# A change to a kernel

A Trainium2 kernel in Tile for eight cores. Each change is traced through the code before it is run; then its result is given, and at the end why.

## The inputs

From the reference program:

~~~python
kernel_name = 'mk_decoder_preln_d1_seqx_r4_d85932'
~~~

The reference program's inputs, by name, type and shape, before any split over the cores:

~~~text
x: bfloat16 [4, 512, 256]
ctx_1024: bfloat16 [4, 64, 256]
L0_attn_query_proj: bfloat16 [16, 16, 256]
L0_attn_key_proj: bfloat16 [16, 16, 256]
L0_attn_value_proj: bfloat16 [16, 64, 256]
L0_attn_output_proj: bfloat16 [256, 16, 64]
L0_xattn_fm_w: bfloat16 [16, 16]
L0_xattn_fm_b: bfloat16 [16]
L0_xattn_fc_w: bfloat16 [256, 512]
L0_xattn_fc_b: bfloat16 [256]
L0_ffn_W_r: bfloat16 [256, 256]
L0_ffn_W_k: bfloat16 [256, 256]
L0_ffn_W_v: bfloat16 [256, 256]
L0_ffn_mu_r: bfloat16 [256]
L0_ffn_mu_k: bfloat16 [256]
~~~

## The kernel

This version passes the check below.

~~~python
import ml_dtypes
import numpy as np
import concourse.bass as bass
from concourse import mybir
from concourse.libnrt import (
    PhysicalAddress,
    get_dma_mask_from_physical,
    logical_to_physical_core_id,
)
F = mybir.ActivationFunctionType
A = mybir.AluOpType
X = mybir.AxisListType.X
BF = mybir.dt.bfloat16
F32 = mybir.dt.float32
HF = mybir.dt.float16
POOL = mybir.EngineType.Pool
B_WO, B_FC, B_WV, B_RK, NB = 0, 8, 12, 14, 22
def input_shard_spec():
    ab = ("core_a", "core_b")
    every = ("core_a", "core_b", "hbm")
    return {
        "x": (ab, None, None),
        "ctx_1024": (ab, None, None),
        "L0_attn_query_proj": (None, "hbm", None),
        "L0_attn_key_proj": ("hbm", None, None),
        "L0_attn_value_proj": ("hbm", None, None),
        "L0_attn_output_proj": (every, None, None),
        "L0_xattn_fc_w": (every, None),
        "L0_ffn_W_r": (every, None),
        "L0_ffn_W_k": (every, None),
        "L0_ffn_W_v": (every, None),
    }
def _peer(arm, rank):
    lg = arm.logical - arm.logical % 8 + rank
    phys = logical_to_physical_core_id(lg % 128, arm.node_id_4, trn_type="TRN2")
    return PhysicalAddress.from_phys(phys), get_dma_mask_from_physical(arm.pa.phys, phys)
def _consts():
    c = np.zeros((128, 128 + 128 + 8 + 4 + 1), np.float32)
    i = np.arange(128)
    c[i, i] = 1.0
    c[:, 128:256] = i[:, None] // 16 == i[None, :] // 16
    c[:, 256:264] = i[:, None] // 16 == np.arange(8)[None, :]
    c[:, 264:268] = ((i[:, None] // 16) % 4 == np.arange(4)[None, :]) / 16.0
    c[:, 268] = np.where(i < 64, 1.0, -1.0)
    sel = np.zeros((128, 512), np.float32)
    for h in range(8):
        sel[h, 64 * h : 64 * h + 64] = -1.0
    return c.astype(ml_dtypes.bfloat16), sel.astype(ml_dtypes.bfloat16), np.eye(128, dtype=np.float16)
def kernel(tc, ins, outs):
    nc = tc.nc
    out = outs[0]
    cst_np, sel_np, idh_np = _consts()
    cst_d = nc.inline_tensor(cst_np, name="cst_tab")
    sel_d = nc.inline_tensor(sel_np, name="sel_tab")
    idh_d = nc.inline_tensor(idh_np, name="idh_tab")
    ALL = [list(range(8))]
    with (
        tc.sbuf_pool(name="w", bufs=1) as wp,
        tc.sbuf_pool(name="wk", bufs=2) as kp,
        tc.psum_pool(name="px", bufs=1) as px,
        tc.manual_schedule(),
    ):
        def T(shape, dt, name):
            return wp.tile(shape, dt, name=name)
        xn = T([128, 4, 256], BF, "xn")
        cst = T([128, 269], BF, "cst")
        idh_t = T([128, 128], HF, "idh")
        sel = T([128, 512], BF, "sel")
        wqk = T([128, 2, 256], BF, "wqk")
        wv = T([128, 4, 256], BF, "wv")
        wn = T([32, NB * 128], HF, "wn")
        wrk = T([32, 2, 256], HF, "wrk")
        mub = T([32, 2, 256], HF, "mub")
        fmw = T([16, 16], BF, "fmw")
        fmb_c = T([16, 1], BF, "fmb_c")
        fmb_r = T([1, 16], BF, "fmb_r")
        fcb = T([128, 256], BF, "fcb")
        one0 = T([128, 128], BF, "one0")
        mxT = T([128, 4, 128], BF, "mxT")
        mxp = T([128, 4, 128], BF, "mxp")
        ctx2 = T([128, 256], BF, "ctx2")
        xw = T([128, 2, 256], BF, "xw")
        g = T([128, 8, 2, 256], BF, "g")
        win = [T([128, 2, 256], HF, f"win{i}") for i in range(4)]
        all_w = T([128, 8, NB * 32], HF, "all_w")
        mine = T([128, NB * 32], HF, "mine")
        hrecv = T([128, 2], HF, "hrecv")
        hsend = T([128, 2], HF, "hsend")
        eps = T([128, 1], F32, "eps")
        ones = T([1, 128], BF, "ones")
        dum = T([128, 1], F32, "dum")
        zer = T([128, 512], BF, "zer")
        nc.vector.memset(fcb[:].bitcast(F32), 0.0)
        xr = ins["x"][0].rearrange("(t p) d -> p t d", p=128)
        nc.sync.dma_start(out=xn[:, 0:2, :], in_=xr[:, 0:2, :])
        nc.scalar.dma_start(out=xn[:, 2:4, :], in_=xr[:, 2:4, :])
        nc.sync.dma_start(out=cst[:], in_=cst_d[:, :])
        nc.scalar.dma_start(out=wqk[:, 1, :], in_=ins["L0_attn_key_proj"].rearrange("h k d -> (h k) d"))
        nc.sync.dma_start(out=wqk[:, 0, :], in_=ins["L0_attn_query_proj"].rearrange("k h d -> h k d"))
        nc.sync.dma_start(out=idh_t[:], in_=idh_d[:, :])
        nc.sync.dma_start(
            out=wv[:],
            in_=ins["L0_attn_value_proj"].rearrange("h v d -> (h v) d").rearrange("(t p) d -> p t d", p=128),
        )
        nc.gpsimd.dma_start(out=wn[:, 0:1024], in_=ins["L0_attn_output_proj"].rearrange("d h v -> d (h v)"))
        nc.gpsimd.dma_start(out=wn[:, 1024:1536], in_=ins["L0_xattn_fc_w"][:, :])
        nc.gpsimd.dma_start(out=wrk[:, 0, :], in_=ins["L0_ffn_W_r"][:, :])
        nc.gpsimd.dma_start(out=wrk[:, 1, :], in_=ins["L0_ffn_W_k"][:, :])
        nc.gpsimd.dma_start(
            out=mub[:, 0, :], in_=ins["L0_ffn_mu_r"].rearrange("(o p) -> o p", o=1).broadcast_to([32, 256])
        )
        nc.gpsimd.dma_start(
            out=mub[:, 1, :], in_=ins["L0_ffn_mu_k"].rearrange("(o p) -> o p", o=1).broadcast_to([32, 256])
        )
        nc.gpsimd.dma_start(out=wn[:, 1536:1792], in_=ins["L0_ffn_W_v"][:, :])
        nc.sync.dma_start(out=ctx2[0:64, :], in_=ins["ctx_1024"][0])
        nc.sync.dma_start(out=ctx2[64:128, :], in_=ins["ctx_1024"][0])
        nc.sync.dma_start(out=fmw[:], in_=ins["L0_xattn_fm_w"][:, :])
        nc.sync.dma_start(out=fmb_c[:], in_=ins["L0_xattn_fm_b"].rearrange("(p o) -> p o", o=1))
        nc.sync.dma_start(out=fmb_r[:], in_=ins["L0_xattn_fm_b"].rearrange("(o p) -> o p", o=1))
        nc.sync.dma_start(out=fcb[0:1, :], in_=ins["L0_xattn_fc_b"].rearrange("(o p) -> o p", o=1))
        nc.sync.dma_start(out=sel[:], in_=sel_d[:, :])
        pid = nc.sync.partition_id()
        half = pid & 1
        nc.sync.dma_start(out=xw[:], in_=ins["x"][0, bass.ds(half * 256, 256), :].rearrange("(t p) d -> p t d", p=128))
        ident = cst[:, 0:128]
        idh = idh_t[:]
        bmask = cst[:, 128:256]
        mk4 = cst[:, 264:268]
        nc.vector.memset(zer[:].bitcast(F32), 0.0)
        nc.vector.memset(eps[:], 1e-5)
        neg1 = T([128, 4], F32, "neg1")
        nc.vector.memset(neg1[:], -1.0)
        nc.scalar.activation(dum[:], eps[:], F.Abs_reciprocal_sqrt)
        nc.vector.memset(hrecv[:], 0.0)
        nc.vector.memset(ones[:], 1.0)
        vs = T([128, 8, 4, 2, 64], HF, "vs")
        for hi in range(2):
            nc.vector.memset(vs[:, hi::2, :, 1 - hi, :].bitcast(F32), 0.0)
        VB = T([128, 8, 2, 33], BF, "VB")
        cc_cm = tc.collective(
            replica_groups=ALL,
            shared_outs=[g[:], hrecv[:], all_w[:]] + [w_[:] for w_ in win],
            sems=8,
        )
        cc = cc_cm.__enter__()
        ps_cm = tc.psum_pool(name="ps", bufs=1)
        pp = ps_cm.__enter__()
        def S(shape=(128, 2, 512), dt=F32, name="s"):
            return pp.tile(list(shape), dt, name=name, tag="s", bufs=3)
        def O(shape=(128, 512), dt=F32, name="o"):
            return px.tile(list(shape), dt, name=name, tag="o", bufs=1)
        def PX(shape=(128, 512), dt=F32, name="o"):
            return px.tile(list(shape), dt, name=name, tag="x", bufs=1)
        def warm(n, dst, cols=512):
            for _ in range(n):
                nc.tensor.matmul(dst, zer[:, 0:128], zer[:, 0:cols])
        wt = PX(name="wt")
        warm(7, wt[:])
        mv = T([128, 4, 2], F32, "mv")
        rs = T([128, 4], F32, "rs")
        xh = T([128, 4, 256], HF, "xh")
        bn = T([128, 4, 6], F32, "bn")
        wqkT = T([128, 2, 2, 128], HF, "wqkT")
        wvT = T([128, 2, 512], HF, "wvT")
        xT = T([128, 2, 512], HF, "xT")
        def stats(t):
            nc.vector.bn_stats(bn[:, t, :], xn[:, t, :])
        def aggr(t):
            nc.vector.bn_aggr(mv[:, t, :], bn[:, t, :])
            nc.scalar.activation(rs[:, t : t + 1], mv[:, t, 1:2], F.Abs_reciprocal_sqrt, bias=eps[:])
        tpx = [S((128, 2, 256), HF, f"tpx{i}") for i in range(2)]
        def apply(t):
            nc.vector.tensor_scalar(
                xh[:, t, :], xn[:, t, :], mv[:, t, 0:1], rs[:, t : t + 1], op0=A.subtract, op1=A.mult
            )
        def tr_h(t):
            for b in range(2):
                nc.tensor.transpose(
                    tpx[t // 2][:, b, 128 * (t % 2) : 128 * (t % 2) + 128], xh[:, t, 128 * b : 128 * b + 128], idh
                )
        tpw = O((128, 2, 2, 128), BF, "tpw")
        for i in (1, 0):
            for b in range(2):
                nc.tensor.transpose(tpw[:, i, b, :], wqk[:, i, 128 * b : 128 * b + 128], ident)
        stats(0)
        stats(1)
        aggr(0)
        stats(2)
        aggr(1)
        stats(3)
        apply(0)
        tr_h(0)
        warm(1, wt[:])
        aggr(2)
        apply(1)
        tr_h(1)
        aggr(3)
        nc.scalar.copy(wqkT[:], tpw[:])
        nc.scalar.activation(dum[:], rs[:, 3:4], F.Exp, scale=-1.0)
        apply(2)
        tr_h(2)
        apply(3)
        def hmask(h, n=512):
            return cst[:, 256 + h : 257 + h].broadcast_to([128, n])
        qT = T([128, 512], HF, "qT")
        kT = T([128, 512], HF, "kT")
        kM = [T([128, 512], HF, f"kM{i}") for i in range(8)]
        pk_ = [O((128, 256), F32, "pk0"), S((128, 256), F32, "pk1")]
        pq_ = [PX((128, 256), F32, "pq0"), S((128, 256), F32, "pq1")]
        tpv = S((128, 2, 512), BF, "tpv")
        def proj(i, dst, hf):
            for b in range(2):
                nc.tensor.matmul(
                    dst, wqkT[:, i, b, :], xT[:, b, 256 * hf : 256 * hf + 256], start=b == 0, stop=b == 1
                )
        tr_h(3)
        warm(1, wt[:])
        nc.vector.tensor_copy(xT[:, :, 0:256], tpx[0][:])
        nc.vector.tensor_copy(xT[:, :, 256:512], tpx[1][:])
        proj(1, pk_[0][:], 0)
        proj(0, pq_[0][:], 0)
        proj(0, pq_[1][:], 1)
        proj(1, pk_[1][:], 1)
        for b in range(2):
            for r in range(4):
                nc.tensor.transpose(tpv[:, b, 128 * r : 128 * r + 128], wv[:, r, 128 * b : 128 * b + 128], ident)
        nc.vector.tensor_tensor(kM[0][:, 0:256], pk_[0][:], hmask(0, 256), op=A.mult)
        nc.vector.tensor_scalar(qT[:, 0:256], pq_[0][:], 0.25, None, op0=A.mult)
        nc.scalar.activation(qT[:, 256:512], pq_[1][:], F.Copy, scale=0.25)
        nc.vector.tensor_tensor(kM[0][:, 256:512], pk_[1][:], hmask(0, 256), op=A.mult)
        nc.vector.tensor_copy(wvT[:, 0, :], tpv[:, 0, :])
        for i in range(2):
            nc.scalar.copy(kT[:, 256 * i : 256 * i + 256], pk_[i][:])
        nc.scalar.copy(wvT[:, 1, :], tpv[:, 1, :])
        def emit_kM(h, parts=1):
            n = 512 // parts
            for i in range(parts):
                nc.gpsimd.tensor_tensor(kM[h][:, n * i : n * i + n], kT[:, n * i : n * i + n], hmask(h, n), op=A.mult)
        vN = T([128, 4, 8, 64], HF, "vN")
        def emit_v(t):
            vv = (PX if t % 2 else O)(name="vv")
            if t < 2:
                warm(2, vv[:])
            for b in range(2):
                nc.tensor.matmul(
                    vv[:], xT[:, b, 128 * t : 128 * t + 128], wvT[:, b, :], start=b == 0, stop=b == 1
                )
            dst = vN[:, t].rearrange("p h v -> p (h v)")
            (nc.vector.tensor_copy if t < 2 else nc.scalar.copy)(dst, vv[:])
        def wsl(blk):
            return all_w[:, :, 32 * blk : 32 * blk + 32]
        WK = T([128, 2, 2, 256], HF, "WK")
        def emit_w_fold():
            wab = wn[:, B_RK * 128 :].rearrange("p (a i c) -> p a i c", a=2, i=2)
            nc.gpsimd.tensor_tensor(wab[:, 0], wrk[:], mub[:], op=A.mult)
            nc.gpsimd.tensor_tensor(wab[:, 1], wrk[:], wab[:, 0], op=A.subtract)
            wvb = wn[:, B_WV * 128 : B_RK * 128]
            nc.gpsimd.tensor_scalar(wvb, wvb, 0.5, None, op0=A.mult)
        tws = {}
        def emit_w_pack0():
            tws["w"] = PX((128, NB, 32), HF, "tw")
            for j in range(NB):
                nc.tensor.transpose(tws["w"][:, j, :], wn[:, 128 * j : 128 * j + 128], idh[0:32, 0:32])
        def emit_w_pack1():
            nc.vector.tensor_copy(mine[:], tws["w"][:].rearrange("p a b -> p (a b)"))
            cc.remote_dma_broadcast_einops(all_w[:], mine[:], remote_sem=cc.sems[7], repeat="R p f -> S p R f")
        def emit_w_land():
            cc.wait_inc(cc.sems[7], 16, acquire=[all_w[:]])
            for ab in range(2):
                for c in range(2):
                    nc.gpsimd.tensor_copy(
                        WK[:, ab, c, :].rearrange("p (r j) -> p r j", r=8), wsl(B_RK + 4 * ab + 2 + c)
                    )
        B2 = T([128, 2, 2, 64], HF, "B2")
        bcol = T([128, 1], F32, "bcol")
        sgn = T([128, 1], F32, "sgn")
        KB = T([128, 4, 4, 64], BF, "KB")
        ctxT = T([128, 2, 128], HF, "ctxT")
        KT = T([128, 4, 64], BF, "KT")
        R16 = T([16, 8, 16], BF, "R16")
        FM = T([16, 8, 16], BF, "FM")
        br = T([128, 16, 16], BF, "br")
        def emit_ctx0():
            nc.gpsimd.tensor_copy(sgn[:], cst[:, 268:269])
            nc.gpsimd.tensor_copy(R16[:], ident[0:16, 0:16].unsqueeze(1).broadcast_to([16, 8, 16]))
            nc.gpsimd.tensor_copy(FM[:], fmw[:].unsqueeze(1).broadcast_to([16, 8, 16]))
            nc.gpsimd.tensor_copy(br[0:1], fmb_r[:].unsqueeze(1).broadcast_to([1, 16, 16]))
        def emit_ctx_t0():
            tws["c"] = PX((128, 2, 128), BF, "tw")
            for b in range(2):
                nc.tensor.transpose(tws["c"][:, b, :], ctx2[:, 128 * b : 128 * b + 128], ident)
        def emit_ctx_t1():
            nc.vector.tensor_copy(ctxT[:], tws["c"][:])
        def emit_ctx_b0():
            pc = tws["b"] = PX((128, 256), F32, "pc")
            r16 = R16[:].rearrange("p a b -> p (a b)")
            nc.tensor.matmul(pc[:, 0:128], FM[:].rearrange("p a b -> p (a b)"), r16)
            nc.tensor.matmul(pc[:, 128:129], r16, fmb_c[:])
        def emit_ctx_b1():
            pc = tws["b"]
            for s in range(2):
                nc.vector.scalar_tensor_tensor(
                    B2[:, :, s, :], pc[:, 0:128].rearrange("p (g e) -> p g e", g=2), 1.0 - 2 * s,
                    bmask.rearrange("p (g e) -> p g e", g=2), op0=A.mult, op1=A.mult,
                )
            nc.vector.tensor_tensor(bcol[:], pc[:, 128:129], sgn[:], op=A.mult)
        zs = T([128, 512], F32, "zs")
        def emit_ctx_z0():
            zc = tws["z"] = PX((128, 512), F32, "zc")
            for gq in range(4):
                nc.tensor.matmul(
                    zc[:, 256 + 64 * gq : 320 + 64 * gq], B2[:, gq % 2].rearrange("p s e -> p (s e)"),
                    ctxT[:, gq // 2, 0:64],
                )
            for b in range(2):
                zb = zc[:, 128 * b : 128 * b + 128]
                nc.tensor.matmul(zb, one0[:], br[:].rearrange("p a b -> p (a b)")[:, 0:128], start=True, stop=False)
                nc.tensor.matmul(
                    zb.rearrange("p (g e) -> p g e", g=2), ctxT[:, b, :], B2[:, :, 0, :], start=False, stop=True
                )
        def emit_ctx_z1():
            nc.vector.tensor_copy(zs[:], tws["z"][:])
        def emit_ctx_z2():
            zc = zs[:]
            nc.scalar.activation(KT[:].rearrange("p g k -> p (g k)"), zc[:, 256:512], F.Exp, bias=bcol[:])
            zv = zc[:, 0:256].rearrange("p (i h e) -> p i h e", i=8, h=2)
            for h in range(2):
                rows = slice(64 * h, 64 * h + 64)
                nc.scalar.activation(VB[rows, :, h, 0:16], zv[rows, :, h, :], F.Exp)
                nc.scalar.activation(VB[rows, :, h, 16:32], zv[rows, :, h, :], F.Exp, scale=-1.0)
        def emit_kb(gq):
            nc.gpsimd.tensor_tensor(
                KB[:, gq],
                KT[:, gq, :].unsqueeze(1).broadcast_to([128, 4, 64]),
                mk4.unsqueeze(2).broadcast_to([128, 4, 64]),
                op=A.mult,
            )
        sums = T([128, 8, 4], F32, "sums")
        rec = T([128, 8, 4], F32, "rec")
        nmx = T([128, 8, 4], F32, "nmx")
        E = [kp.tile([128, 4, 512], HF, name=f"E{i}", tag=f"E{i}", bufs=1) for i in range(3)]
        sc = {}
        def emit_S(gi):
            h, m2 = gi // 2, gi % 2
            if gi == 0:
                sc[gi] = [PX(name="sc")[:], O(name="sc")[:]]
            else:
                t = S(name="sc")
                sc[gi] = [t[:, 0, :], t[:, 1, :]]
                sc[gi, "t"] = t
            for j in range(2):
                m = 2 * m2 + j
                nc.tensor.matmul(sc[gi][j], kM[h][:, 128 * m : 128 * m + 128], qT[:])
        def emit_max(gi):
            h, m2 = gi // 2, gi % 2
            if gi == 0:
                for j in range(2):
                    nc.vector.tensor_reduce(nmx[:, h, j : j + 1], sc[gi][j], op=A.max, axis=X, negate=True)
            else:
                nc.vector.tensor_reduce(
                    nmx[:, h, 2 * m2 : 2 * m2 + 2], sc[gi, "t"][:], op=A.max, axis=X, negate=True
                )
        def emit_exp(gi):
            h, m2 = gi // 2, gi % 2
            for j in range(2):
                m = 2 * m2 + j
                nc.scalar.activation(
                    E[h % 3][:, m, :], sc[gi][j], F.Exp, bias=nmx[:, h, m : m + 1],
                    accum_out=sums[:, h, m : m + 1],
                )
        def emit_vs(h, eng, ms=slice(0, 4)):
            n = ms.stop - ms.start
            if h in (4, 5):
                nc.gpsimd.tensor_tensor(rec[:, h, ms], sums[:, h, ms], neg1[:], op=A.pow)
            else:
                nc.vector.reciprocal(rec[:, h, ms], sums[:, h, ms])
            eng.tensor_tensor(
                vs[:, h, ms, h % 2, :], vN[:, ms, h, :], rec[:, h, ms].unsqueeze(2).broadcast_to([128, n, 64]),
                op=A.mult,
            )
        po = [None]
        def emit_AV(h, ms=(0, 1, 2, 3), halves=(0, 1)):
            hi = h % 2
            if h < 6:
                if hi == 0 and ms[0] == 0:
                    po[0] = O(name="po")
                parts = [(po[0][:], slice(0, 512))]
            else:
                parts = []
                for i in halves:
                    if hi == 0 and ms[0] == 0:
                        po[0] = po[0] if i else {}
                        po[0][i] = S((128, 256), F32, "po")
                    parts.append((po[0][i][:], slice(256 * i, 256 * i + 256)))
            for m in ms:
                for p, sl in parts:
                    nc.tensor.matmul(
                        p, vs[:, h, m].rearrange("p a v -> p (a v)"), E[h % 3][:, m, sl],
                        start=hi == 0 and m == 0, stop=hi == 1 and m == 3,
                    )
        oTs = {}
        def emit_send(i):
            oT = kp.tile([128, 512], HF, name="oT")
            if i == 1:
                nc.scalar.copy(oT[:], po[0][:])
            elif i < 3:
                nc.vector.tensor_copy(oT[:], po[0][:])
            else:
                nc.vector.tensor_copy(oT[:, 0:256], po[0][0][:])
                nc.scalar.copy(oT[:, 256:512], po[0][1][:])
            oTs[i] = oT
        def emit_trig(i):
            oT = oTs[i]
            for arm in tc.SwitchCoreId([POOL]):
                me = arm.logical % 8
                q = me % 2
                pa, mask = _peer(arm, me ^ 1)
                assert mask == 0xFFFF
                cc.remote_dma_fused(
                    [
                        bass.RemoteDMATransfer(
                            dma_engine_mask=mk,
                            src=oT[:, 256 * hf : 256 * hf + 256],
                            dst=bass.Dst(win[i][:, q, :], rid=to.rid, pnc=to.pnc, write_sem=cc.sems[i].sem),
                        )
                        for mk, hf, to in ((0x00FF, 1 - q, pa), (0xFF00, q, arm.pa))
                    ]
                )
        def emit_recv(i):
            cc.wait_inc(cc.sems[i], 16, acquire=[win[i][:]])
        nc.gpsimd.memset(mxT[:], 0.0)
        nc.gpsimd.memset(mxp[:], 0.0)
        nc.gpsimd.memset(br[:], 0.0)
        nc.gpsimd.memset(one0[:], 0.0)
        nc.gpsimd.memset(one0[0:1, :], 1.0)
        nc.gpsimd.memset(VB[:], 0.0)
        nc.gpsimd.memset(VB[0:64, :, 0, 32:33], 1.0)
        nc.gpsimd.memset(VB[64:128, :, 1, 32:33], 1.0)
        emit_kM(1, 2)
        emit_kM(2)
        emit_w_fold()
        emit_kM(3)
        emit_S(0)
        emit_max(0)
        emit_S(1)
        emit_max(1)
        x1 = {}
        def emit_x1(t, pieces):
            if t not in x1:
                x1[t] = (PX if t == 1 else O)((128, 256), F32, f"x1{t}")
                nc.tensor.matmul(x1[t][:], ident, xw[:, t, :], start=True, stop=False, skip_group_check=True)
            for i in pieces:
                for q in range(2):
                    nc.tensor.matmul(
                        x1[t][:].rearrange("p (r j) -> p r j", r=8),
                        win[i][:, q, 128 * t : 128 * t + 128], wsl(B_WO + 4 * q + i),
                        start=False, stop=(i == 3 and q == 1), skip_group_check=True,
                    )
        for gi in range(16):
            h = gi // 2
            if gi + 2 < 16:
                emit_S(gi + 2)
            if gi == 4:
                emit_w_pack0()
                emit_AV(0)
            elif gi % 2 == 0 and gi > 5:
                emit_AV(h - 2, (2, 3))
            if gi == 13:
                emit_vs(6, nc.vector, slice(0, 2))
            elif gi == 14:
                emit_vs(6, nc.vector, slice(2, 4))
                emit_send(2)
                emit_trig(2)
            elif gi == 15:
                emit_vs(7, nc.vector, slice(0, 2))
            elif gi % 2 == 0 and h > 1:
                emit_vs(h - 1, nc.gpsimd)
                if 4 <= h + 3 < 8:
                    emit_kM(h + 3)
            emit_exp(gi)
            if gi == 3:
                emit_v(2)
                emit_v(3)
                emit_vs(0, nc.gpsimd)
                emit_kM(4)
            if gi + 2 < 16:
                emit_max(gi + 2)
            if gi == 1:
                emit_v(0)
                emit_v(1)
            if gi in (6, 10):
                emit_send((gi - 6) // 4)
            if gi in (8, 10):
                emit_trig((gi - 8) // 2)
            if gi == 4:
                emit_w_pack1()
            if gi % 2 == 1 and 1 < h < 7:
                emit_AV(h - 1, (0, 1))
            if gi == 5:
                emit_ctx0()
                emit_ctx_t0()
            elif gi == 6:
                emit_ctx_t1()
            elif gi == 8:
                emit_ctx_b0()
            elif gi == 9:
                emit_ctx_b1()
            elif gi == 10:
                emit_ctx_z0()
            elif gi == 11:
                emit_ctx_z1()
            elif gi == 12:
                emit_w_land()
                emit_recv(0)
            elif gi == 13:
                emit_recv(1)
            elif gi == 14:
                emit_AV(6, (0, 1), (0,))
                emit_x1(1, (0, 1))
            elif gi == 15:
                emit_AV(6, (0, 1), (1,))
                emit_AV(6, (2, 3))
                emit_AV(7, (0, 1))
                emit_recv(2)
        emit_ctx_z2()
        emit_kb(0)
        emit_kb(1)
        emit_vs(7, nc.vector, slice(2, 4))
        emit_AV(7, (2, 3))
        emit_send(3)
        emit_trig(3)
        emit_kb(2)
        emit_kb(3)
        ps_cm.__exit__(None, None, None)
        pq_cm = tc.psum_pool(name="pq", bufs=1)
        pq = pq_cm.__enter__()
        def BG(shape, dt, name):
            return pq.tile(list(shape), dt, name=name, tag="b", bufs=4)
        def O2(shape, dt, name):
            return pq.tile(list(shape), dt, name=name, tag="o2", bufs=2)
        emit_x1(1, (2,))
        emit_x1(0, (0, 1, 2))
        nc.scalar.activation(dum[:], sums[:, 7, 3:4], F.Abs_reciprocal_sqrt)
        emit_recv(3)
        emit_x1(1, (3,))
        emit_x1(0, (3,))
        TT = (1, 0)
        mv_ = {t: T([128, 2], F32, f"mvp{t}") for t in TT}
        rs_ = {t: T([128, 1], F32, f"rsp{t}") for t in TT}
        bn_ = {t: T([128, 6], F32, f"bnp{t}") for t in TT}
        xq = {t: T([128, 256], HF, f"xq{t}") for t in TT}
        def bn_st(t):
            nc.vector.bn_stats(bn_[t][:], x1[t][:])
            nc.vector.bn_aggr(mv_[t][:], bn_[t][:])
        def ln_ars(t):
            nc.scalar.activation(rs_[t][:], mv_[t][:, 1:2], F.Abs_reciprocal_sqrt, bias=eps[:])
        def ln_stats(t):
            bn_st(t)
            ln_ars(t)
        def ln_apply(t):
            nc.vector.tensor_scalar(xq[t][:], x1[t][:], mv_[t][:, 0:1], rs_[t][:], op0=A.subtract, op1=A.mult)
        def tr_x(t):
            tq = O2((128, 2, 128), HF, "tq")
            for b in range(2):
                nc.tensor.transpose(tq[:, b, :], xq[t][:, 128 * b : 128 * b + 128], idh)
            return tq
        def fill(n):
            w_ = O2((128, 512), F32, "wt2")
            warm(n, w_[:])
        qTt, oTt = {}, {}
        UN = [(t, b) for t in TT for b in range(2)]
        wt2 = BG((128, 512), F32, "wt2")
        warm(5, wt2[:])
        for t in TT:
            ln_stats(t)
        for t in TT:
            ln_apply(t)
        nc.scalar.activation(dum[:], rs_[0][:], F.Exp, scale=-1.0)
        sn = {u_: BG((128, 2, 256), F32, "sn") for u_ in UN}
        def fs(n):
            warm(n, sn[0, 1][:, 0, :], 256)
        for t in TT:
            tq = tr_x(t)
            if t == 1:
                fs(1)
            qTt[t] = kp.tile([128, 2, 128], HF, name="qTt")
            nc.vector.tensor_copy(qTt[t][:], tq[:])
        Q = {t: kp.tile([128, 4, 128], BF, name="Q") for t in TT}
        ET = {t: kp.tile([128, 8, 128], BF, name="ET") for t in TT}
        ob = {t: kp.tile([128, 2, 8, 32], BF, name="ob") for t in TT}
        st, u = {}, {}
        def emit_Q(t, b):
            zq = O2((128, 2, 128), F32, "zq")
            for g2 in range(2):
                nc.tensor.matmul(zq[:, g2, :], B2[:, g2].rearrange("p s e -> p (s e)"), qTt[t][:, b, :])
            nc.scalar.activation(Q[t][:, 2 * b : 2 * b + 2, :], zq[:], F.Exp, bias=bcol[:])
        def emit_sn(t, b):
            for g2 in range(2):
                gq = 2 * b + g2
                nc.tensor.matmul(sn[t, b][:, g2, :], Q[t][:, gq, :], KB[:, gq].rearrange("p h k -> p (h k)"))
            nc.vector.tensor_reduce(
                mxp[:, UN.index((t, b)), 0:8], sn[t, b][:].rearrange("p g (h k) -> p (g h) k", k=64), op=A.max, axis=X
            )
        def emit_tm(t, b, eng):
            tm = O2((128, 128), BF, "tm")
            nc.tensor.transpose(tm[:], mxp[:, UN.index((t, b)), :], ident)
            eng(mxT[0:8, UN.index((t, b)), :], tm[0:8, :])
        def emit_st_kb(t, b):
            st[t, b] = BG((128, 4, 128), F32, "st")
            for j in range(4):
                i = 4 * b + j
                c = 128 * (i % 2)
                nc.tensor.matmul(
                    st[t, b][:, j, :], KB[:, i // 2].rearrange("p h k -> p (h k)")[:, c : c + 128],
                    Q[t][:, i // 2, :], start=j == 0, stop=False, skip_group_check=True,
                )
        def emit_st_sel(t, b):
            for j in range(4):
                nc.tensor.matmul(
                    st[t, b][:, j, :], sel[:, 128 * j : 128 * j + 128], mxT[:, UN.index((t, b)), :], start=False, stop=True,
                    skip_group_check=True,
                )
            nc.scalar.activation(ET[t][:, 4 * b : 4 * b + 4, :], st[t, b][:], F.Exp)
        def fz(n, i=0):
            warm(n, ff[TT[i]][i][:], 256)
        def emit_u(t, b):
            u[t, b] = BG((128, 4, 66), F32, "u")
            for j in range(4):
                i = 4 * b + j
                nc.tensor.matmul(
                    u[t, b][:, j, :], ET[t][:, i, :], VB[:, i].rearrange("p h f -> p (h f)"),
                    start=True, stop=True, skip_group_check=True,
                )
        def emit_ob(t, b):
            ru = kp.tile([128, 8], F32, name="ru")
            uv = u[t, b][:].rearrange("p j (h f) -> p (j h) f", f=33)
            nc.vector.reciprocal(ru[:], uv[:, :, 32])
            nc.vector.tensor_tensor(
                ob[t][:, b], uv[:, :, 0:32], ru[:].unsqueeze(2).broadcast_to([128, 8, 32]), op=A.mult
            )
        def emit_to(t, b, eng):
            obf = ob[t][:].rearrange("p b h f -> p (b h f)")
            if b == 0:
                oTt[t] = kp.tile([128, 4, 128], BF, name="oTt")
            to = O2((128, 2, 128), BF, "to")
            for c in range(2):
                nc.tensor.transpose(to[:, c, :], obf[:, 256 * b + 128 * c : 256 * b + 128 * c + 128], ident)
            eng(oTt[t][:, 2 * b : 2 * b + 2, :], to[:])
        def emit_fc(t, b):
            for c in (2 * b, 2 * b + 1):
                nc.tensor.matmul(
                    x1[t][:].rearrange("p (r j) -> p r j", r=8), oTt[t][:, c, :], wsl(B_FC + c),
                    start=False, stop=c == 3, skip_group_check=True,
                )
        ff = {}
        act, dve = nc.scalar.copy, nc.vector.tensor_copy
        emit_Q(1, 0)
        emit_Q(1, 1)
        emit_sn(1, 0)
        emit_Q(0, 0)
        emit_sn(1, 1)
        emit_Q(0, 1)
        emit_sn(0, 0)
        emit_tm(1, 0, act)
        emit_st_kb(1, 0)
        emit_sn(0, 1)
        emit_tm(1, 1, act)
        emit_st_sel(1, 0)
        emit_st_kb(1, 1)
        emit_st_sel(1, 1)
        emit_tm(0, 0, dve)
        emit_st_kb(0, 0)
        emit_u(1, 0)
        emit_tm(0, 1, dve)
        emit_ob(1, 0)
        emit_st_sel(0, 0)
        emit_st_kb(0, 1)
        emit_u(1, 1)
        emit_ob(1, 1)
        emit_st_sel(0, 1)
        nc.scalar.activation(dum[:], ET[0][:, 7, 0:1], F.Abs_reciprocal_sqrt, bias=eps[:])
        emit_to(1, 0, dve)
        emit_u(0, 0)
        nc.tensor.matmul(x1[1][:], one0[:], fcb[:], start=False, stop=False, skip_group_check=True)
        nc.tensor.matmul(x1[0][:], one0[:], fcb[:], start=False, stop=False, skip_group_check=True)
        emit_ob(0, 0)
        emit_to(1, 1, dve)
        emit_fc(1, 0)
        emit_u(0, 1)
        ff[1] = [BG((128, 256), F32, "ff") for _ in range(2)]
        emit_ob(0, 1)
        emit_to(0, 0, act)
        emit_fc(1, 1)
        fz(1)
        bn_st(1)
        emit_to(0, 1, act)
        ln_ars(1)
        emit_fc(0, 0)
        emit_fc(0, 1)
        fz(1)
        xp = T([128, 2, 257], HF, "xp")
        y = T([128, 2, 256], BF, "y")
        kr_, th_ = {}, {}
        def emit_xp(t):
            tq = tr_x(t)
            if t == 1:
                nc.vector.tensor_copy(hsend[:], tq[:, :, 127])
            nc.vector.tensor_copy(xp[:, :, 1 + 128 * t : 129 + 128 * t], tq[:])
            if t == 1:
                for arm in tc.SwitchCoreId([POOL]):
                    me = arm.logical % 8
                    if me % 2 == 0:
                        pa, mask = _peer(arm, me ^ 1)
                        cc.remote_dma(
                            hrecv[:], hsend[:], remote_sem=cc.sems[4], pid=pa.pnc, routing_id=pa.rid,
                            dma_engine_mask=mask,
                        )
                    else:
                        cc.wait_inc(cc.sems[4], 16, acquire=[hrecv[:]])
        def emit_shift(t, ab, parts=(0, 1)):
            sl = slice(1 - ab + 128 * t, 129 - ab + 128 * t)
            if 0 in parts:
                for c in range(2):
                    for d in range(2):
                        nc.tensor.matmul(
                            ff[t][0][:, 128 * d : 128 * d + 128], WK[:, ab, c, 128 * d : 128 * d + 128],
                            xp[:, c, sl], start=ab + c + d == 0, stop=ab == 1 and c == 1, skip_group_check=True,
                        )
            if 1 in parts:
                for c in range(2):
                    nc.tensor.matmul(
                        ff[t][1][:].rearrange("p (r j) -> p r j", r=8), xp[:, c, sl],
                        wsl(B_RK + 4 * ab + c), start=ab + c == 0, stop=ab + c == 2,
                    )
        def emit_ka(t):
            kr_[t] = kp.tile([128, 256], F32, name="kr")
            nc.scalar.activation(kr_[t][:], ff[t][0][:], F.Relu)
            ka = kp.tile([128, 2, 128], BF, name="ka")
            nc.scalar.activation(ka[:].rearrange("p d n -> p (d n)"), kr_[t][:], F.Square)
            kr_[t] = ka
        def emit_th(t):
            th_[t] = kp.tile([128, 256], F32, name="th")
            nc.scalar.activation(th_[t][:], ff[t][1][:], F.Tanh, scale=0.5)
        def emit_out(t):
            kv = O2((128, 256), F32, "kv")
            for d in range(2):
                nc.tensor.matmul(
                    kv[:].rearrange("p (r j) -> p r j", r=8), kr_[t][:, d, :], wsl(B_WV + d),
                    start=d == 0, stop=d == 1,
                )
            tmp = kp.tile([128, 256], F32, name="tmp")
            nc.vector.scalar_tensor_tensor(tmp[:], th_[t][:], 1.0, kv[:], op0=A.add, op1=A.mult)
            nc.vector.tensor_tensor(y[:, t, :], tmp[:], x1[t][:], op=A.add)
            for arm in tc.SwitchCoreId([POOL]):
                me = arm.logical % 8
                pa, mask = _peer(arm, 0)
                cc.remote_dma(
                    g[:, me, t, :], y[:, t, :], remote_sem=cc.sems[5 + t], pid=pa.pnc, routing_id=pa.rid,
                    dma_engine_mask=mask,
                )
        ln_apply(1)
        bn_st(0)
        ln_ars(0)
        emit_xp(1)
        ff[0] = [BG((128, 256), F32, "ff") for _ in range(2)]
        nc.scalar.activation(dum[:], rs_[0][:], F.Tanh)
        ln_apply(0)
        fz(2, 1)
        emit_shift(1, 0)
        emit_xp(0)
        fz(2, 1)
        emit_shift(1, 1)
        emit_ka(1)
        emit_th(1)
        emit_shift(0, 0)
        nc.vector.tensor_copy(xp[:, :, 0], hrecv[:])
        emit_shift(0, 1, (0,))
        emit_out(1)
        emit_ka(0)
        emit_shift(0, 1, (1,))
        emit_th(0)
        emit_out(0)
        for t in TT:
            for arm in tc.SwitchCoreId([POOL, mybir.EngineType.SP]):
                me = arm.logical % 8
                if me == 0:
                    tot = 0
                    for r in range(8):
                        src, _ = _peer(arm, r)
                        tot += bin(get_dma_mask_from_physical(src.phys, arm.pa.phys)).count("1")
                    cc.wait_inc(cc.sems[5 + t], tot, acquire=[g[:, :, t, :]])
                    nc.sync.dma_start(
                        out=out.rearrange("b (h t p) d -> p (b h) t d", h=2, p=128)[:, :, t, :], in_=g[:, :, t, :]
                    )
        pq_cm.__exit__(None, None, None)
        cc_cm.__exit__(None, None, None)
~~~

## The check

Each version is built for the chip and then run in the instruction-level simulator with its race detector on. The run must end, and the outputs must be finite and agree with the reference within bounds. A version can fail by a data race, a semaphore race, a deadlock, NaN or inf, wrong values, a read of memory that it has not written, or a refusal by the build. The simulator fills memory that was never written with NaN and refuses most reads of bytes that still belong to an earlier tile. Tile gives a tile its slot at its first write; tiles of one tag take their slots in the order in which the code first writes them, while other ready work may be reordered; a deadlock over slots is found when the kernel is built. The race detector takes semaphore waits and drains, with what follows from them, as order. Queue order serves between TensorE's matmuls and transposes, except in the row-tile case below; on another engine it does not order a compute instruction's write after an earlier compute instruction's read, whatever the distance. It also counts as data races, when nothing orders them, two engines on one PSUM bank and 32-partition quadrant, reads included; two matmuls from different row tiles of one tiling mode into one bank and quadrant; and two Pool instructions in which different Q7 cores both read or both write the same 16 partitions, the cores being counted from each operand's start partition. A wait on an engine's compute instruction covers its earlier compute instructions. Most reads of SBUF or PSUM bytes last written under another tensor's name are refused, padding included.

## Change 1, to the kernel above

~~~diff
--- before.py
+++ after.py
@@ -354,7 +354,7 @@
                 nc.tensor.matmul(sc[gi][j], kM[h][:, 128 * m : 128 * m + 128], qT[:])
         def emit_max(gi):
             h, m2 = gi // 2, gi % 2
-            if gi == 0:
+            if gi < 2:
                 for j in range(2):
                     nc.vector.tensor_reduce(nmx[:, h, j : j + 1], sc[gi][j], op=A.max, axis=X, negate=True)
             else:
@@ -550,9 +550,13 @@
         rs_ = {t: T([128, 1], F32, f"rsp{t}") for t in TT}
         bn_ = {t: T([128, 6], F32, f"bnp{t}") for t in TT}
         xq = {t: T([128, 256], HF, f"xq{t}") for t in TT}
+        def bn_raw(t):
+            nc.vector.bn_stats(bn_[t][:], x1[t][:])
+        def bn_ag(t):
+            nc.vector.bn_aggr(mv_[t][:], bn_[t][:])
         def bn_st(t):
-            nc.vector.bn_stats(bn_[t][:], x1[t][:])
-            nc.vector.bn_aggr(mv_[t][:], bn_[t][:])
+            bn_raw(t)
+            bn_ag(t)
         def ln_ars(t):
             nc.scalar.activation(rs_[t][:], mv_[t][:, 1:2], F.Abs_reciprocal_sqrt, bias=eps[:])
         def ln_stats(t):
@@ -572,10 +576,13 @@
         UN = [(t, b) for t in TT for b in range(2)]
         wt2 = BG((128, 512), F32, "wt2")
         warm(5, wt2[:])
-        for t in TT:
-            ln_stats(t)
-        for t in TT:
-            ln_apply(t)
+        bn_st(1)
+        ln_ars(1)
+        bn_raw(0)
+        ln_apply(1)
+        bn_ag(0)
+        ln_ars(0)
+        ln_apply(0)
         nc.scalar.activation(dum[:], rs_[0][:], F.Exp, scale=-1.0)
         sn = {u_: BG((128, 2, 256), F32, "sn") for u_ in UN}
         def fs(n):
@@ -605,6 +612,8 @@
         def emit_tm(t, b, eng):
             tm = O2((128, 128), BF, "tm")
             nc.tensor.transpose(tm[:], mxp[:, UN.index((t, b)), :], ident)
+            if eng is None:
+                return tm
             eng(mxT[0:8, UN.index((t, b)), :], tm[0:8, :])
         def emit_st_kb(t, b):
             st[t, b] = BG((128, 4, 128), F32, "st")
@@ -632,12 +641,15 @@
                     u[t, b][:, j, :], ET[t][:, i, :], VB[:, i].rearrange("p h f -> p (h f)"),
                     start=True, stop=True, skip_group_check=True,
                 )
-        def emit_ob(t, b):
-            ru = kp.tile([128, 8], F32, name="ru")
-            uv = u[t, b][:].rearrange("p j (h f) -> p (j h) f", f=33)
-            nc.vector.reciprocal(ru[:], uv[:, :, 32])
+        ru = {}
+        def uv(t, b):
+            return u[t, b][:].rearrange("p j (h f) -> p (j h) f", f=33)
+        def emit_rec(t, b):
+            ru[t, b] = kp.tile([128, 8], F32, name="ru")
+            nc.vector.reciprocal(ru[t, b][:], uv(t, b)[:, :, 32])
+        def emit_mul(t, b):
             nc.vector.tensor_tensor(
-                ob[t][:, b], uv[:, :, 0:32], ru[:].unsqueeze(2).broadcast_to([128, 8, 32]), op=A.mult
+                ob[t][:, b], uv(t, b)[:, :, 0:32], ru[t, b][:].unsqueeze(2).broadcast_to([128, 8, 32]), op=A.mult
             )
         def emit_to(t, b, eng):
             obf = ob[t][:].rearrange("p b h f -> p (b h f)")
@@ -646,6 +658,10 @@
             to = O2((128, 2, 128), BF, "to")
             for c in range(2):
                 nc.tensor.transpose(to[:, c, :], obf[:, 256 * b + 128 * c : 256 * b + 128 * c + 128], ident)
+            if eng is None:
+                return to
+            put_to(t, b, to, eng)
+        def put_to(t, b, to, eng):
             eng(oTt[t][:, 2 * b : 2 * b + 2, :], to[:])
         def emit_fc(t, b):
             for c in (2 * b, 2 * b + 1):
@@ -672,26 +688,33 @@
         emit_tm(0, 0, dve)
         emit_st_kb(0, 0)
         emit_u(1, 0)
-        emit_tm(0, 1, dve)
-        emit_ob(1, 0)
+        tm_ = emit_tm(0, 1, None)
+        emit_rec(1, 0)
+        dve(mxT[0:8, 3, :], tm_[0:8, :])
+        emit_mul(1, 0)
         emit_st_sel(0, 0)
         emit_st_kb(0, 1)
         emit_u(1, 1)
-        emit_ob(1, 1)
+        emit_rec(1, 1)
+        emit_mul(1, 1)
         emit_st_sel(0, 1)
         nc.scalar.activation(dum[:], ET[0][:, 7, 0:1], F.Abs_reciprocal_sqrt, bias=eps[:])
-        emit_to(1, 0, dve)
+        to10 = emit_to(1, 0, None)
         emit_u(0, 0)
+        emit_rec(0, 0)
+        put_to(1, 0, to10, dve)
+        emit_mul(0, 0)
         nc.tensor.matmul(x1[1][:], one0[:], fcb[:], start=False, stop=False, skip_group_check=True)
         nc.tensor.matmul(x1[0][:], one0[:], fcb[:], start=False, stop=False, skip_group_check=True)
-        emit_ob(0, 0)
-        emit_to(1, 1, dve)
+        emit_u(0, 1)
+        to11 = emit_to(1, 1, None)
+        emit_rec(0, 1)
+        put_to(1, 1, to11, dve)
+        emit_mul(0, 1)
         emit_fc(1, 0)
-        emit_u(0, 1)
         ff[1] = [BG((128, 256), F32, "ff") for _ in range(2)]
-        emit_ob(0, 1)
+        emit_fc(1, 1)
         emit_to(0, 0, act)
-        emit_fc(1, 1)
         fz(1)
         bn_st(1)
         emit_to(0, 1, act)
@@ -759,8 +782,9 @@
                     g[:, me, t, :], y[:, t, :], remote_sem=cc.sems[5 + t], pid=pa.pnc, routing_id=pa.rid,
                     dma_engine_mask=mask,
                 )
+        bn_raw(0)
         ln_apply(1)
-        bn_st(0)
+        bn_ag(0)
         ln_ars(0)
         emit_xp(1)
         ff[0] = [BG((128, 256), F32, "ff") for _ in range(2)]
~~~

### Trace

1. The diff, hunk by hunk.
 - `emit_max`: the branch test `gi == 0` becomes `gi < 2`. It touches `nmx` (SBUF `[128, 8, 4]` F32, bufs=1) and PSUM tiles `sc[0]`, `sc[1]`.
 - `bn_st` is split into `bn_raw` and `bn_ag`. It touches `bn_`, `mv_`, `x1`.
 - The first LN of the tail is reordered over t=1 and t=0, touching `mv_`, `rs_`, `xq`.
 - `emit_tm` may return its `tm` (tag "o2", bufs=2) without copying into `mxT`.
 - `emit_ob` becomes `emit_rec` and `emit_mul`, with `ru` tiles (bufs=2) kept in a dict and `u` tiles of tag "b" (bufs=4).
 - `emit_to` may return `to` (tag "o2"), and `put_to` copies it into `oTt`.
 - The call sequence is rewritten: the last `mxT` copy, the four rec/mul pairs, `emit_u(0, 1)` earlier, `emit_fc(1, 1)` before `emit_to(0, 0, act)`.
 - `bn_raw(0)` is placed before `ln_apply(1)`, and `bn_ag(0)` after it.

2. `emit_max`, by hand. The branch body is `nmx[:, h, j : j + 1], sc[gi][j]` for j in 0, 1. At gi=0, h=0 and m2=0, so columns 0 and 1 of `nmx[:, 0]` take the negated maxima of query blocks m=0 and 1, as before.
 At gi=1, h = 1 // 2 = 0 and m2 = 1. `emit_S(1)` takes the else branch: `sc[gi] = [t[:, 0, :], t[:, 1, :]]`, and its matmuls use m = 2 and 3. The operands of the new reductions are legal: VectorE may read PSUM, with one PSUM input each and an SBUF output.
 The index, however, is `j : j + 1` with no `2 * m2`. The maxima of blocks 2 and 3 therefore land in `nmx[:, 0, 0:2]`, over those of blocks 0 and 1. Before the change the else branch wrote `nmx[:, h, 2 * m2 : 2 * m2 + 2]`, that is `nmx[:, 0, 2:4]`.

3. Does any other line write `nmx[:, 0, 2:4]`? `nmx` is made by `T([128, 8, 4], F32, "nmx")`, with no memset. Its only writers are the two branches of `emit_max`.
 - gi=2: h=1, m2=0, columns 0:2 of h=1.
 - gi=3: h=1, m2=1, columns 2:4 of h=1.
 - gi=9, a middle trip: h=4, columns 2:4 of h=4.
 - gi=15: h=7, columns 2:4 of h=7.
 None has h=0 again. The eight bytes per partition of `nmx[:, 0, 2:4]` have no writer in the kernel.

4. Who reads them? `emit_exp(gi)` uses `bias=nmx[:, h, m : m + 1]` with `m = 2 * m2 + j`. On the loop trip gi=0 it reads m=0 and 1. Those columns now hold the values of blocks 2 and 3, since `emit_max(1)` precedes the loop. That alone shifts each row's exponent and its accumulated sum by one factor, which `rec` divides out unless the exponent leaves the range.
 On trip gi=1 it reads `nmx[:, 0, 2:3]` and `nmx[:, 0, 3:4]`: a ScalarE activation whose `[128, 1]` bias was never written. The wait on which Tile would hang this read has no producer either. The memory is filled with NaN, so exp(x + NaN) in `E[0][:, 2:4, :]` and `sums[:, 0, 2:4]` would be NaN, carried by `emit_vs(0, ...)` and `emit_AV(0)` into the head's output. The read itself comes before all of that, and it occurs on every schedule and every core.

5. Does the overwrite race? `emit_max(0)` and `emit_max(1)` both write `nmx[:, 0, 0:2]` on VectorE, and ScalarE reads it afterwards. Tile tracks RAW, WAR and WAW and makes the waits, so no race follows from it.

6. The LN reordering. `bn_raw(0)` writes `bn_[0]` and `bn_ag(0)` reads it two lines later. `ln_apply(1)` sits between and uses `mv_[1]` and `rs_[1]`, both written by `bn_st(1)` and `ln_ars(1)`. `ln_apply(0)` follows `ln_ars(0)`. In the last hunk `bn_raw(0)` reads `x1[0]` after `emit_fc(0, 1)`, and `ln_apply(1)` still follows `ln_ars(1)`. Every read has its producer.

7. Is `mxT` index 3 right? `UN` is (1,0), (1,1), (0,0), (0,1), so `UN.index((0, 1))` is 3 and `dve(mxT[0:8, 3, :], tm_[0:8, :])` fills what `emit_st_sel(0, 1)` reads. The slot of `tm_` is held across `emit_rec(1, 0)` only; no other "o2" tile is written before its copy. Closed.

8. "o2" around `to10` and `to11`: `to10` is read by `put_to(1, 0, ...)` before `to11` is first written, and `to11` is read before `emit_to(0, 0, act)`. Two slots are enough.

9. Tag "b", in order of first writes: wt2, sn×4, st(1,0), st(1,1), st(0,0), u(1,0), st(0,1), u(1,1), u(0,0), u(0,1), then the two `ff`. With four slots taken in turn:
 - u(0,0) takes the slot of st(0,0), whose exp is in `emit_st_sel(0, 0)`, earlier.
 - u(0,1) takes that of u(1,0), last read by `emit_mul(1, 0)`, earlier.
 - the two `ff` take those of st(0,1) and u(1,1), whose last readers are `emit_st_sel(0, 1)` and `emit_mul(1, 1)`, earlier.
 Each slot is freed by a line already issued, so no cycle arises.

10. `ru`: each `emit_rec` is followed by its own `emit_mul` before the next `emit_rec`, so two slots suffice. `emit_mul(0, 0)` reads `ru[0, 0]` after `put_to(1, 0, ...)`, which does not touch it.

11. `emit_fc`: (1, 0) reads `oTt[1][:, 0:2]`, filled by `put_to(1, 0, ...)`. (1, 1) reads columns 2:4, filled by `put_to(1, 1, ...)` a few lines earlier. `emit_to` with `eng` None still creates `oTt[1]` at b=0. `emit_to(0, 0, act)` follows `emit_mul(0, 0)`, and `emit_to(0, 1, act)` follows `emit_mul(0, 1)`. The one0/fcb matmuls remain ahead of all fc matmuls on x1. Closed.

12. Weighing. The tail edits hold together: order, slots and indices each close. The head edit does not. `gi < 2` sends gi=1 into an index meant for m2=0, so `nmx[:, 0, 2:4]` is never written and `emit_exp(1)` reads it. NaN in E and sums would be the consequence of that read, so the unwritten read ranks first and the non-finite values second. Neither a race nor a deadlock was found. The forecast is a failure at the read of unwritten `nmx` in the second exp group of head 0.

Verdict before the run: it reads memory that it has not written, or goes out of bounds (chance of passing: 2 in 100).

### Result

The version read memory that it had not written, or went out of bounds.

~~~text
concourse.bass_interp.WorkerFailure: Worker process crashed during simulation: 1 (exit code 1), 2 (exit code 1), 3 (exit code 1), 4 (exit code 1), 5 (exit code 1), 6 (exit code 1), 7 (exit code 1), 8 (exit code 1)
Worker 1 raised RuntimeError: Attempt to read data for sbuf tensor nmx_283 (id: 71) accessed memory that's uninitialized
(The other workers' errors are in this exception's `raised`, and on stderr.)
~~~

## Trying a fix

Steps 2 to 4 found it. The message's `nmx_283` (id 71, worker 1) is the never-written `nmx[:, 0, 2:4]` read by `emit_exp(1)`; all eight workers exit. The slice needs `2 * m2`, which keeps the split per block.

~~~diff
--- before.py
+++ after.py
@@ -357,5 +357,6 @@
             if gi < 2:
                 for j in range(2):
-                    nc.vector.tensor_reduce(nmx[:, h, j : j + 1], sc[gi][j], op=A.max, axis=X, negate=True)
+                    m = 2 * m2 + j
+                    nc.vector.tensor_reduce(nmx[:, h, m : m + 1], sc[gi][j], op=A.max, axis=X, negate=True)
             else:
                 nc.vector.tensor_reduce(
~~~

For gi=0 the columns stay 0 and 1; for gi=1 they become 2 and 3, so all four biases of head 0 have their own writer. No tile, slot or semaphore is added. The remaining risk is a second fault in the reordered tail, which the early read hid. Recounting tags "o2" and "b" and the two `ru` slots shows every last reader issued before reuse, so a pass is likely. Chance of passing: 93 in 100.

The patched version passed the check.

The run confirms that the offset `2 * m2 + j` removes the refused read and that the reordered tail passes with it; the patched version was not run on a chip. The patch cures the fault. It adds no order and gives up no part of the change: the max of gi=1 stays split per block. No run tested a tail hunk alone, so none is proven by itself.

## Why change 1 failed

The rule that decides is the check's: most reads of SBUF that nothing has written are refused, this activation's read of its bias among them. Before the change, the test `gi == 0` admitted one trip with m2 = 0, where `j` and `2 * m2 + j` are the same column, and gi=1 went to the branch with the offset. On a chip (not run) the bias of blocks 2 and 3 would be leftover bytes; the Trainium skill's page "ScalarE: Activation LUTs" has ACTIVATE compute func(scale * in + bias), so the exponentials could overflow or vanish: harm.

The trace in hindsight. Steps 2 to 4 decided it, and their finding holds.
Step 9 counts rightly on its own premise, but the premise, four slots "taken in turn", is false. `fs(1)` makes `sn[0, 1]` the second tile written, so in turn the sixth, st(1,0), would need its slot before `emit_sn(0, 1)` has read it, and the order could not run. The two `ff` written next are also `ff[1][0]` and, by `fz(2, 1)`, `ff[0][1]`, not the pair of `ff[1]`. Step 2 is wrong to call the blocks m "query blocks": m slices `kM`, which is made from the key projection. None of this touches the verdict.
The pass of the patched version settles the doubts about order and slots in steps 6 to 11 for the simulator, since the patch leaves those edits in place.

To carry over. When a branch written for one loop value is opened to another, recompute every index in its body for the new value, and check that each column the removed branch used to write still has a writer before its read.
